# A change to a kernel

A Trainium2 kernel in raw Bass. Each change is traced through the code before it is run; then its result is given, and at the end why.

## The inputs

From the reference program:

~~~python
kernel_name = 'mk_audio_tower_d2_tok_aud1d768_r4_823f70'
~~~

The reference program's inputs, by name, type and shape:

~~~text
x: float32 [16, 40000]
L0_tok_mel_filters: float32 [40, 51]
L0_tok_dct: float32 [13, 40]
L0_tok_w_proj: float32 [13, 192]
L0_tok_b_proj: float32 [192]
L0_attn_w_qkv: float32 [192, 576]
L0_attn_w_proj: float32 [192, 192]
L0_attn_b_proj: float32 [192]
L0_ffn_Wr: float32 [192, 8]
L0_ffn_br: float32 [8]
L0_ffn_Wgu: float32 [8, 192, 384]
L0_ffn_bgu: float32 [8, 384]
L0_ffn_Wd: float32 [8, 192, 192]
L0_ffn_bd: float32 [8, 192]
L1_attn_w_qkv: float32 [576, 192]
L1_attn_b_qkv: float32 [576]
L1_attn_w_proj: float32 [192, 192]
L1_attn_b_proj: float32 [192]
L1_attn_projection: float32 [64, 16]
L1_ffn_router_w: float32 [16, 192]
L1_ffn_w1: float32 [192, 3072]
L1_ffn_w2: float32 [3072, 192]
~~~

## The kernel

This version passes the check below. Parts that the changes do not touch are left out, as marked.

~~~python
from contextlib import ExitStack
import numpy as np
import concourse.bass as bass
from concourse import mybir
F32 = mybir.dt.float32
ALU = mybir.AluOpType
ACT = mybir.ActivationFunctionType
AX = mybir.AxisListType
B = 16
P = 125
N = 2 * P
G = 2 * B
C = 192
HEADS = 12
DH = C // HEADS
VW = DH + 1
FRAME = 100
BINS = FRAME // 2 + 1
MELS = 40
MFCC = 13
TOPK = 100
E0 = 8
# ... lines 23 to 25 left out
M = 64
EPS_LN = 1e-5
EPS_LOG = 1e-6
EPS_RELU = 1e-3
ALPHA = 1.702
LIMIT = 7.0
BIG = 3.0e38
CH = 2 * N
NCH = B * N // CH
ROUNDS = (TOPK + 7) // 8
WINDOW = 16
AIM = TOPK - WINDOW // 2 - 0.5
GUESS = 0.2833 / 2.7
FULL = 1024.0
SHIFT = (WINDOW - 0.5) / 2
EDGE = (WINDOW / 2) ** 2 - ((WINDOW - 1) / 2) ** 2
SLOPE = 1.0 / (2.7 * 193.2)
FAR = 4096.0
UH = 4
UT = 2 * UH
UNITS = 3 * B
UB = 6
class Chain:
    def __init__(self, eng, sem):
        self.eng, self.sem, self.k = eng, sem, 0
    def start(self):
        self.eng.sem_clear(self.sem)
        self.k = 0
    def mark(self, ins):
        self.k += 1
        ins.then_inc(self.sem, 1)
    def settle(self):
        if self.k:
            self.wait()
    def wait(self, but=0):
        self.eng.wait_ge(self.sem, self.k - but)
    def link(self, ins):
        self.mark(ins)
        self.wait()
def ge(eng, sem, value):
    if isinstance(value, int) and value <= 0:
        return
    eng.wait_ge(sem, value)
def batches(eng, body):
    body(0, 0, True, False)
    body(1, 1, False, False)
    with eng.Fori(2, B - 2, 2) as i:
        body(i, 0, False, False)
        body(i + 1, 1, False, False)
    body(B - 2, 0, False, False)
    body(B - 1, 1, False, True)
def unit(b, g, p, k):
    n = g - k
    bb, gg, pp = b + n // 3, n % 3, (p + n // 3) % 2
    if isinstance(bb, int) and not 0 <= bb < B:
        return None
    return bb, gg, pp, 3 * bb + gg, 3 * pp + gg
def qk_slot(u):
    return u[4] % 2
n_par = qk_slot
X_AT = 40
LG_AT = 41
COMB_AT = 46
UP_AT = 47
DOWN_AT = UP_AT + 3
END_AT = UP_AT + 15
CN_AT = END_AT + 3
CX_AT = CN_AT + 1
CQ_AT = CX_AT + 1
CF_AT = CQ_AT + 2
CC_AT = CF_AT + 6
CO_AT = CC_AT + 1
CT_AT = CO_AT + 1
CP_AT = CT_AT + 1
CEND_AT = CP_AT + 1
SLOTS = 12 * (B - 1) + CEND_AT + 1
GUS, DNS = 3, 4
RING = 4
def slots():
    for T in range(SLOTS):
        yield T, T // 12, T // 4 % 3, T % 4, T // 12 % 2
def at_slot(T, offset):
    b, rest = divmod(T - offset, 12)
    return b if rest == 0 and 0 <= b < B else None
def m0_at(T, offset):
    b, t = divmod(T - offset, 12)
    return (b, t) if 0 <= b < B else None
def has(b):
    return not isinstance(b, int) or 0 <= b < B
def build(nc, d, out):
    with ExitStack() as ctx:
        def sb(name, shape):
            return ctx.enter_context(nc.sbuf_tensor(name, shape, F32))
        def sem(name):
            return ctx.enter_context(nc.semaphore(name))
        bank = [ctx.enter_context(nc.psum_tensor(f"bank{i}", [128, 512], F32)) for i in range(8)]
# ... lines 122 to 128 left out
        at = [0]
        def phase():
            at[0] = 0
        def own(shape, area=arena):
            n = int(np.prod(shape[1:]))
            at[0] += n
            assert at[0] <= area.shape[1], (at[0], area.shape)
            v = area[0:shape[0], at[0] - n:at[0]]
            names = "abcde"[:len(shape) - 1]
            if len(names) == 1:
                return v
            sizes = {k: x for k, x in zip(names, shape[1:])}
            return v.rearrange(f"p ({' '.join(names)}) -> p {' '.join(names)}", **sizes)
# ... lines 142 to 153 left out
        sums = [sb(f"sums{i}", [P, 2, 6]) for i in range(3)]
# ... lines 155 to 157 left out
        mv = [sb(f"mv{i}", [P, G, 2]) for i in range(4)]
        std = sb("std", [P, G, 1])
        rstd = [sb(f"rstd{i}", [P, G, 1]) for i in range(4)]
        xn = sb("xn", [P, 2, 2, 256])
        xT = sb("xT", [128, 2, 2, N])
# ... lines 163 to 174 left out
        T_LO, Y_LO, T_HI, Y_HI = range(4)
# ... lines 176 to 194 left out
        side = ctx.enter_context(nc.sbuf_tensor("side", [P, 2, 3 * UT], mybir.dt.int32))
        lost = ctx.enter_context(nc.sbuf_tensor("lost", [1, 1], mybir.dt.int32))
        badi = ctx.enter_context(nc.sbuf_tensor("badi", [1, 1], mybir.dt.int32))
# ... lines 198 to 219 left out
        rows = nc.dram_tensor("comb_rows", [2, E0, N], F32, kind="Internal").ap()
# ... lines 221 to 238 left out
        loaded = {n: sem("ld_" + n) for n in ("tok", "a", "b", "c", "d")}
# ... lines 240 to 279 left out
        ring_set = [sem(f"ring_set{i}") for i in range(RING)]
        up_ps = [sem("up_ps0"), sem("up_ps1")]
        gate_set, u_set, tanh_set = sem("gate_set"), sem("u_set"), sem("tanh_set")
        gc_set, act_set = sem("gc_set"), sem("act_set")
        gelu_set = sem("gelu_set")
        hid_set = [sem("hid_set0"), sem("hid_set1")]
        down_ps = [sem("down_ps0"), sem("down_ps1")]
        stored = [sem("stored_even"), sem("stored_odd")]
        cq_ps, cq_set = sem("cq_ps"), sem("cq_set")
        cv_ps, cv_set = sem("cv_ps"), sem("cv_set")
        f_ps, f_set = sem("f_ps"), sem("f_set")
        ctx_ps, ctx_set = sem("ctx_ps"), sem("ctx_set")
        co_ps = sem("co_ps")
        block = ctx.enter_context(nc.Block())
        LOADS = {
            "tok": ["dct", "wtok", "dft", "mel2"],
            "a": ["iota", "ident", "a_qk", "a_v", "a_p"],
            "b": ["b_r", "b_bg", "b_bu", "b_bd"],
            "c": ["c_qk", "c_v", "c_bd", "c_p"],
            "d": ["d_r", "d_1", "d_2"],
        }
        n_loads = {k: 16 * len(v) for k, v in LOADS.items()}
        n_loads["tok"] += 32
        n_loads["c"] += 48
        MO = {0: dict(ph=1, E=E0, load="b"), 1: dict(ph=3, E=E1, load="d")}
        def ring_value(b, s):
            return 64 * b + (16, 32, 64)[s // RING]
        @block.sync
        def _(sp):
            def load_up(n):
                ge(sp, up_ps[0], n + 1 - GUS)
                s = n % 12
                for i, name in enumerate(("b_g", "b_u")):
                    sp.dma_start(wgu[:, n % GUS, i, :, :],
                                 d[name][:, :, 128 * s:128 * s + 128]).then_inc(wgu_set[n % GUS], 16)
            def load_down(n):
                ge(sp, down_ps[0], n + 1 - DNS)
                sp.dma_start(wdn[:, n % DNS, :], d["b_d"][:, n % 12, :]).then_inc(wdn_set[n % DNS], 16)
            def spread_rows(b):
                dr = rows[b % 2]
                sp.wait_ge(ct_set[0], b + 1)
                ge(sp, gc_set, 12 * (b - 1))
                sp.dma_start(dr, combT[0:E0, b % 2, :]).then_inc(row_set[0], 16)
                sp.wait_ge(row_set[0], 16 * (b + 1))
                for s in range(T0):
                    n = 12 * b + s
                    ge(sp, gc_set, n + 1 - RING)
                    dst = ring[:, s % RING, :]
                    if s < E0:
                        sp.dma_start(dst, dr[s:s + 1, :].to_broadcast([128, N])).then_inc(ring_set[s % RING], 16)
                    else:
                        for lo in (0, 1):
                            e = 2 * (s - E0) + lo
                            sp.dma_start(dst[64 * lo:64 * lo + 64, :],
                                         dr[e:e + 1, :].to_broadcast([64, N])).then_inc(ring_set[s % RING], 16)
                    if n + 2 < 12 * B:
                        load_up(n + 2)
                    if n + 1 < 12 * B:
                        load_down(n + 1)
            sp.dma_start(frames, d["frames"]).then_inc(loaded["tok"], 16)
            for k in ("tok", "a", "b", "c", "d"):
                if k == "d":
                    load_up(0)
                    load_up(1)
                    load_down(0)
                    for b in range(B):
                        spread_rows(b)
                    sp.wait_ge(h_set["B"], B)
                if k == "tok":
                    sp.dma_start(mel_tok[MELS:MELS + 1, :], d["btok"]).then_inc(loaded["tok"], 16)
                for name in LOADS[k]:
                    sp.dma_start(w[name][:], d[name]).then_inc(loaded[k], 16)
                if k == "c":
                    bias, of = w["c_bqk"], d["c_bqk"]
                    sp.dma_start(bias[:, 0:4], of).then_inc(loaded[k], 16)
                    sp.dma_start(bias[64:128, 4:8], of[0:64, :]).then_inc(loaded[k], 16)
                    sp.dma_start(bias[0:64, 4:8], of[64:128, :]).then_inc(loaded[k], 16)
        @block.gpsimd
        def _(pool):
            pool.memset(lge, 1.0)
            pool.memset(ones_col[:], 1.0)
            pool.memset(c_log[:], EPS_LOG)
            pool.memset(c_ln[:], EPS_LN)
            pool.memset(vaug[:], 1.0)
            pool.memset(vc[:], 1.0)
            pool.memset(cbd[:], 0.0)
            pool.memset(lg[:], -BIG)
            pool.memset(carrier[0:1, 1:4], 0.0)
            pool.memset(t8[:], -BIG).then_inc(consts_set, 1)
            def spread(b, p):
                pool.wait_ge(row_set[1], (b + 1) * 16)
                ge(pool, hid_set[1], (b - 1) * 12)
                pool.tensor_tensor(carrier[0:1, 1:2], carrier[0:1, 2:3], carrier[0:1, 2:3], ALU.add)
                ins = pool.partition_broadcast(cbcs[:, p, :, :].rearrange("q e n -> q (e n)"), crows)
                ins.then_inc(bc_set, 1)
            def body(b, p, first, last):
                if first:
                    spread(0, 0)
                if not last:
                    spread(b + 1, 1 - p)
            batches(pool, body)
        @block.tensor
        def _(pe):
            ident = w["ident"]
            def two_k(dst, lhs, rhs):
                for t in (0, 1):
                    ins = pe.matmul(dst, lhs(t), rhs(t), start=t == 0, stop=t == 1)
                return ins
            def transposes(src, dst):
                for t in (0, 1):
                    for half in (0, 1):
                        ins = pe.transpose(dst[:, t * N + half * P:t * N + half * P + P],
                                           src[:, half, 128 * t:128 * t + 128], ident[0:P, 0:P])
                return ins
            def x_transpose(ph, b, p, src=None):
                pe.wait_ge(xn_set[ph], b + 1)
                transposes(xn[:, p, :, :] if src is None else src, bank[0]).then_inc(xt_ps[ph], 1)
            def token_major(dst, b, p, wt, n, src=xT):
                for half in (0, 1):
                    ins = two_k(dst[0:P, half * n:half * n + n],
                                lambda t: src[:, p, t, half * P:half * P + P],
                                lambda t: wt[:, t, :])
                return ins
            pe.wait_ge(loaded["tok"], n_loads["tok"])
            pe.wait_ge(consts_set, 1)
            pe.matmul(bank[5][0:MELS, 0:C], w["dct"][:], w["wtok"][:],
                      start=True, stop=True).then_inc(w_tok_ps, 1)
            for c in range(NCH + 2):
                if c < NCH:
                    ge(pe, sq_set, c - 1)
                    pe.matmul(bank[c % 2][0:2 * BINS, 0:CH], w["dft"][:],
                              frames[:, c * CH:(c + 1) * CH], start=True, stop=True).then_inc(dft_ps, 1)
                if 1 <= c <= NCH:
                    k = c - 1
                    pe.wait_ge(sq_set, k + 1)
                    ge(pe, log_set, k)
                    pe.matmul(bank[4][0:MELS, 0:CH], w["mel2"][:], sq[:, k % 2, :],
                              start=True, stop=True).then_inc(mel_ps, 1)
                if c >= 2:
                    k = c - 2
# ... lines 420 to 427 left out
                    ins.then_inc(tok_ps, 1)
            pe.wait_ge(loaded["a"], n_loads["a"])
            pe.wait_ge(under_set, 1)
            def a_qk(u):
                b, g, p, n, _ = u
                pe.wait_ge(xt_set[0], b + 1)
                ge(pe, qk_set, n)
                ge(pe, bad_read, n - 5)
                for i in (0, 1):
                    ins = two_k(bank[1][:, i * N:(i + 1) * N],
                                lambda t: w["a_qk"][:, t, g, i, :],
                                lambda t: xT[:, p, t, :])
                ins.then_inc(qk_ps, 1)
            def a_v(b, p):
                pe.wait_ge(xt_set[0], min(b + 2, B))
                token_major(bank[0], b, p, w["a_v"], C).then_inc(v_ps, 1)
            def a_scores(u, s):
                n = u[3]
                if s == 0:
                    pe.wait_ge(qk_set, n + 1)
                ge(pe, s_set, UH * n + s)
                r = 32 * s
                for half in (0, 1):
                    ins = pe.matmul(bank[2][0:P, half * (N + 1):(half + 1) * (N + 1)],
                                    qk[r:r + DH, qk_slot(u), 0, half * P:half * P + P],
                                    qk[r:r + DH, qk_slot(u), 1, :], start=True, stop=True)
                ins.then_inc(s_ps, 1)
            def a_flag(n):
                pe.wait_ge(bad_set, n + 1)
                ge(pe, bad_read, n)
                pe.wait_ge(qk_set, min(n + 6, UNITS))
                pe.matmul(bank[1][0:1, 2 * N:2 * N + 1], bad[:], ones_col[0:P, :],
                          start=True, stop=True).then_inc(bad_ps, 1)
            def a_pt(u, s):
                n = u[3]
                pe.wait_ge(p_set, UH * n + s + 1)
                ge(pe, pt_set, UH * n + s)
                for kh in (0, 1):
                    for half in (0, 1):
                        ins = pe.transpose(
                            bank[3][0:P, kh * N + half * P:kh * N + half * P + P],
                            p_sb[:, s % 2, half, kh * P:kh * P + P], ident[0:P, 0:P])
                ins.then_inc(pt_ps, 1)
            def a_pv(u, s):
# ... lines 472 to 482 left out
                ins.then_inc(pv_ps, 1)
            def o_transpose(k, b, dst):
                pe.wait_ge(o_set[k], b + 1)
                transposes(o_sb[:], dst).then_inc(ot_ps[k], 1)
            def project(k, b, dst, wp):
                pe.wait_ge(ot_set[k], b + 1)
                for half in (0, 1):
                    ins = two_k(dst[0:P, half * C:(half + 1) * C],
                                lambda t: oT[:, t, half * P:half * P + P],
                                lambda t: wp[:, t, :])
                ins.then_inc(proj_ps[k], 1)
            def a_proj(b):
                project(0, b, bank[0], w["a_p"])
            def route(m, b, p):
                E = MO[m]["E"]
                pe.wait_ge(xt_set[MO[m]["ph"]], b + 1)
                if m == 0:
                    token_major(bank[0], b, p, w["b_r"], E, xTb).then_inc(lg_ps[0], 1)
                else:
                    ge(pe, ct_set[1], b)
                    token_major(bank[4], b, p, w["d_r"], E).then_inc(lg_ps[1], 1)
            def comb_transpose(m, b, p):
                pe.wait_ge(comb_set[m], b + 1)
                E = MO[m]["E"]
                for half in (0, 1):
                    ins = pe.transpose(bank[4 * m][0:E, 64 + half * P:64 + half * P + P],
                                       comb[:, half, 0:E], ident[0:P, 0:P])
                ins.then_inc(ct_ps[m], 1)
            def m0_up(b, s):
                n = 12 * b + s
                pe.wait_ge(wgu_set[n % GUS], 32 * (n // GUS + 1))
                ge(pe, u_set, n)
                for i in (0, 1):
                    ins = two_k(bank[5][:, i * N:(i + 1) * N],
                                lambda t: wgu[:, n % GUS, i, t, :], lambda t: xTb[:, b % 2, t, :])
                ins.then_inc(up_ps[0], 1)
            def m0_down(b, s):
                D = bank[6]
# ... lines 521 to 536 left out
            def c_qk(b, i):
                if i == 0:
                    pe.wait_ge(xt_set[2], b + 1)
                    ge(pe, h_set["C"], b)
                else:
                    pe.wait_ge(cq_set, 4 * b + 2)
                for tile in (0, 1):
                    at = (0, 128, C, 256)[2 * i + tile]
                    ins = two_k(bank[7][:, tile * N:(tile + 1) * N],
                                lambda t: w["c_qk"][:, t, at:at + 128], lambda t: xTc[:, t, :])
                ins.then_inc(cq_ps, 1)
            def c_v(b):
                pe.wait_ge(xt_set[2], b + 1)
                pe.wait_ge(bad_read, min(3 * b + 13, UNITS))
                for half in (0, 1):
                    ins = two_k(bank[1][0:P, half * C:half * C + C],
                                lambda t: xTc[:, t, half * P:half * P + P], lambda t: w["c_v"][:, t, :])
                ins.then_inc(cv_ps, 1)
            def c_feature(b, u):
# ... lines 556 to 559 left out
                F = bank[7]
# ... lines 561 to 575 left out
            def c_ctx(b):
                pe.wait_ge(f_set, 6 * b + 6)
                pe.wait_ge(cv_set, b + 1)
                for t in range(HEADS // 2):
                    for half in (0, 1):
                        ins = pe.matmul(bank[7][:, t * 2 * VW:(t + 1) * 2 * VW],
                                        kp[:, half, 128 * t:128 * t + 128],
                                        vc[:, half, 2 * t:2 * t + 2, :],
                                        start=half == 0, stop=half == 1)
                ins.then_inc(ctx_ps, 1)
            def c_out(b):
                pe.wait_ge(ctx_set, b + 1)
                for half in (0, 1):
                    for t in range(HEADS // 2):
                        at = (half * HEADS + 2 * t) * VW
                        ins = pe.matmul(bank[7][0:P, at:at + 2 * VW],
                                        qp[:, t, half * P:half * P + P], cbd[:, t, :],
                                        start=True, stop=True)
                ins.then_inc(co_ps, 1)
            x_transpose(0, 0, 0)
            a_qk(unit(0, 0, 0, 0))
            pe.wait_ge(loaded["b"], n_loads["b"])
            pe.wait_ge(loaded["c"], n_loads["c"])
            pe.wait_ge(bd2_set, 1)
            for T, i, g, s, p in slots():
# ... lines 601 to 629 left out
                if step:
# ... lines 631 to 633 left out
                    elif t < 8:
                        c_feature(b, t - 2)
                    elif t == 8:
                        c_ctx(b)
                    elif t == 9:
                        c_out(b)
                    elif t == 10:
                        o_transpose(1, b, bank[7])
                    else:
                        project(1, b, bank[7], w["c_p"])
                if was[0]:
                    a_pv(*was)
                b = at_slot(T, LG_AT)
                if b is not None:
                    route(0, b, b % 2)
                b = at_slot(T, CX_AT)
                if b is not None:
                    pe.wait_ge(dl_set[0], min(b + 3, B))
                    x_transpose(2, b, b % 2, xnb)
                if g == 1 and s == 3 and has(i + 1):
                    ge(pe, v_set, i)
                    ge(pe, dl_set[0], i - 2)
                    ge(pe, xt_set[2], i - 4)
                    x_transpose(0, i + 1, 1 - p)
                if g == 2 and s == 0 and has(i):
                    ge(pe, dl_set[0], i - 2)
                    a_v(i, p)
                if g == 2 and s == 3 and has(i - 2):
                    ge(pe, ct_set[0], i - 2)
                    pe.wait_ge(v_set, min(i + 1, B))
                    o_transpose(0, i - 2, bank[0])
                step = m0_at(T, UP_AT)
                if step:
                    m0_up(*step)
            def m1_up(b, p, s):
                ge(pe, gelu_set, 12 * b + s - 2)
                for i in (0, 1):
                    at = 128 * (2 * s + i)
                    ins = two_k(bank[1 + s % 3][:, i * N:(i + 1) * N],
                                lambda t: w["d_1"][:, t, at:at + 128], lambda t: xT[:, p, t, :])
                ins.then_inc(up_ps[1], 1)
            def m1_down(b, p, s):
                D = bank[5 + p]
                if s == 0:
                    ge(pe, h_set["D"], b - 1)
                pe.wait_ge(hid_set[1], 12 * b + s + 1)
                for i in (0, 1):
                    for half in (0, 1):
                        ins = pe.matmul(D[0:P, half * C:(half + 1) * C],
                                        hid[:, s % 2, i, half * P:half * P + P], w["d_2"][:, 2 * s + i, :],
                                        start=(s == 0 and i == 0 and half == 0),
                                        stop=(s == 11 and i == 1), skip_group_check=True)
                ins.then_inc(down_ps[1], 1)
            def moe():
                pe.wait_ge(loaded["d"], n_loads["d"])
                def body(b, p, first, last):
                    if first:
                        x_transpose(3, 0, 0)
                        route(1, 0, 0)
                        comb_transpose(1, 0, 0)
                    for s in range(12):
                        m1_up(b, p, s)
                        if s >= 2:
                            m1_down(b, p, s - 2)
                        elif not first:
                            m1_down(b - 1, 1 - p, 10 + s)
                        if not last:
                            if s == 1:
                                x_transpose(3, b + 1, 1 - p)
                            if s == 2:
                                route(1, b + 1, 1 - p)
                            if s == 6:
                                comb_transpose(1, b + 1, 1 - p)
                batches(pe, body)
                m1_down(B - 1, 1, 10)
                m1_down(B - 1, 1, 11)
            moe()
        @block.scalar
        def _(sc):
            sc.wait_ge(consts_set, 1)
            for c in range(NCH + 1):
                if c < NCH:
                    sc.wait_ge(dft_ps, c + 1)
                    ge(sc, mel_ps, c - 1)
                    sc.activation(sq[:, c % 2, :], bank[c % 2][0:2 * BINS, 0:CH],
                                  ACT.Square).then_inc(sq_set, 1)
                if c >= 1:
                    k = c - 1
                    sc.wait_ge(mel_ps, k + 1)
                    ge(sc, tok_ps, k - 1)
                    sc.activation(lge[0:MELS, k % 2, :], bank[4][0:MELS, 0:CH], ACT.Ln,
                                  bias=c_log[0:MELS, :]).then_inc(log_set, 1)
            def norm_std(ph):
                sc.wait_ge(stat_set[ph], B)
                sc.activation(std[:], mv[ph][:, :, 1:2], ACT.Sqrt, bias=c_ln[0:P, :]).then_inc(std_set[ph], 1)
            def x_copy(ph, b, p, users, dst=xT):
                sc.wait_ge(xt_ps[ph], b + 1)
                for s, v in users:
                    ge(sc, s, v)
                sc.copy(dst[:, p, 0, :], bank[0][:, 0:N])
                sc.copy(dst[:, p, 1, :], bank[0][:, N:2 * N]).then_inc(xt_set[ph], 1)
            def o_copy(k, b, src):
                sc.wait_ge(ot_ps[k], b + 1)
                if k == 0:
                    ge(sc, proj_ps[1], b - 3)
                else:
                    sc.wait_ge(proj_ps[0], min(b + 4, B))
                sc.copy(oT[:, 0, :], src[:, 0:N])
                sc.copy(oT[:, 1, :], src[:, N:2 * N]).then_inc(ot_set[k], 1)
            norm_std(0)
            def a_qk(u):
                n = u[3]
                sc.wait_ge(qk_ps, n + 1)
                ge(sc, s_ps, UH * (n - 1))
                sc.copy(qk[:, qk_slot(u), 0, 0:N], bank[1][:, 0:N])
                sc.activation(qk[:, qk_slot(u), 1, 0:N], bank[1][:, N:2 * N], ACT.Copy,
                              accum_out=qk[:, qk_slot(u), 1, N:N + 1]).then_inc(qk_set, 1)
            def a_v(b, p):
                sc.wait_ge(v_ps, b + 1)
                ge(sc, pv_ps, 12 * (b - 1))
                for half in (0, 1):
                    ins = sc.copy(vaug[:, p, half, :, 0:DH],
                                  bank[0][0:P, half * C:(half + 1) * C].rearrange("p (a d) -> p a d", a=HEADS))
                ins.then_inc(v_set, 1)
            def a_s(u, s):
                n, ub = u[3:]
                if s == 0:
                    ge(sc, p_set, UH * (n - 5))
                sc.wait_ge(s_ps, UH * n + s + 1)
                sc.copy(s_sb[:, ub, 2 * s:2 * s + 2, :].rearrange("p t n -> p (t n)"),
                        bank[2][0:P, 0:2 * (N + 1)]).then_inc(s_set, 1)
# ... lines 765 to 785 left out
            def a_pt(u, s):
                n = u[3]
                sc.wait_ge(pt_ps, UH * n + s + 1)
                ge(sc, pv_ps, UH * n + s - 1)
                sc.copy(pT[:, s % 2, :, :].rearrange("p g n -> p (g n)"),
                        bank[3][0:P, 0:2 * N]).then_inc(pt_set, 1)
            def a_exp(u, s):
                n, ub = u[3:]
                ge(sc, p_set, UH * n + s - 1)
                for half in (0, 1):
                    t = 2 * s + half
                    ins = sc.activation(e_sb[:, s % 2, half, :], s_sb[:, ub, t, 0:N], ACT.Exp,
                                        bias=nmx[:, ub, t:t + 1], scale=float(DH) ** -0.5)
                ins.then_inc(e_set, 1)
            x_copy(0, 0, 0, [])
            a_qk(unit(0, 0, 0, 0))
            def ct_copy(m, b, p):
                E = MO[m]["E"]
                sc.wait_ge(ct_ps[m], b + 1)
                ge(sc, row_set[m], 16 * (b - 1))
                if m == 0:
                    ge(sc, down_ps[0], 12 * (b - 1))
                sc.copy(combT[0:E, p, :], bank[4 * m][0:E, 64:64 + N]).then_inc(ct_set[m], 1)
            def send_row(b, p):
                sc.wait_ge(ct_set[1], b + 1)
                ge(sc, bc_set, b)
                sc.dma_start(crows, combT[0:E1, p, :]).then_inc(row_set[1], 16)
            def store(b, p):
                sc.wait_ge(h_set["D"], b + 1)
                sc.dma_start(out[b], osb[:, p, :, :]).then_inc(stored[p], 16)
            def r_exp(m, b):
                E = MO[m]["E"]
                sc.wait_ge(dl_set[m], b + 1)
                sc.activation(el[:, :, 0:E], dl[:, :, 0:E], ACT.Exp).then_inc(el_set[m], 1)
            def b_std(b):
                sc.wait_ge(stat_set[1], b + 1)
                ge(sc, rstd_set[1], b)
                sc.activation(std[:, 2 * b:2 * b + 2, :], mv[1][:, 2 * b:2 * b + 2, 1:2], ACT.Sqrt,
                              bias=c_ln[0:P, :]).then_inc(std_set[1], 1)
            def c_std(b):
                sc.wait_ge(stat_set[2], b + 1)
                sc.activation(std[:, 2 * b:2 * b + 2, :], mv[2][:, 2 * b:2 * b + 2, 1:2], ACT.Sqrt,
                              bias=c_ln[0:P, :]).then_inc(std_set[2], 1)
            def c_x_copy(b):
                sc.wait_ge(xt_ps[2], b + 1)
                ge(sc, cq_ps, 2 * b)
                ge(sc, cv_ps, b)
                sc.copy(xTc[:, 0, :], bank[0][:, 0:N])
                sc.copy(xTc[:, 1, :], bank[0][:, N:2 * N]).then_inc(xt_set[2], 1)
            def c_qk(b, i):
                sc.wait_ge(cq_ps, 2 * b + i + 1)
                ge(sc, f_ps, 6 * b)
                for tile in (0, 1):
                    sc.activation(qT[:, i, tile, :], bank[7][:, tile * N:(tile + 1) * N], ACT.Identity,
                                  bias=bhalf[:, (0, 1, 2, 7)[2 * i + tile]:(1, 2, 3, 8)[2 * i + tile]],
                                  scale=float(DH) ** -0.25).then_inc(cq_set, 1)
            def c_v(b):
                sc.wait_ge(cv_ps, b + 1)
                ge(sc, ctx_ps, b)
                for half in (0, 1):
                    ins = sc.copy(vc[:, half, :, 0:DH],
                                  bank[1][0:P, half * C:(half + 1) * C].rearrange("p (a d) -> p a d", a=HEADS))
                ins.then_inc(cv_set, 1)
            def m0_tanh(b, s):
                n = 12 * b + s
                sc.wait_ge(gate_set, n + 1)
                ge(sc, act_set, n - 1)
                sc.activation(tanh[:, s % 2, :], gate[:, s % 2, :], ACT.Tanh,
                              scale=ALPHA / 2).then_inc(tanh_set, 1)
            sc.wait_ge(bhalf_set, 1)
            for T, i, g, s, p in slots():
# ... lines 857 to 896 left out
                if b is not None:
                    x_copy(1, b, b % 2, [(up_ps[0], 12 * (b - 1))], xTb)
                b = at_slot(T, LG_AT + 1)
                if b is not None:
                    r_exp(0, b)
                if g == 1 and s == 3 and has(i + 1):
                    x_copy(0, i + 1, 1 - p, [(v_ps, i), (qk_ps, 3 * i)])
                b = at_slot(T, COMB_AT)
                if b is not None:
                    ct_copy(0, b, b % 2)
                step = m0_at(T, UP_AT + 1)
                if step:
                    m0_tanh(*step)
            def moe():
                norm_std(3)
                def body(b, p, first, last):
                    if first:
                        x_copy(3, 0, 0, [])
                        r_exp(1, 0)
                        ct_copy(1, 0, 0)
                        send_row(0, 0)
                    for s in range(12):
                        sc.wait_ge(up_ps[1], 12 * b + s + 1)
                        ge(sc, hid_set[1], 12 * b + s - 1)
                        sc.activation(gl[:, s % 2, :, :].rearrange("p i n -> p (i n)"),
                                      bank[1 + s % 3][:, 0:2 * N],
                                      ACT.Gelu_apprx_tanh).then_inc(gelu_set, 1)
                        if s == 9 and not first:
                            store(b - 1, 1 - p)
                        if not last:
                            if s == 1:
                                x_copy(3, b + 1, 1 - p, [(up_ps[1], 12 * b)])
                            if s == 3:
                                r_exp(1, b + 1)
                            if s == 6:
                                ct_copy(1, b + 1, 1 - p)
                                send_row(b + 1, 1 - p)
                batches(sc, body)
            moe()
            store(B - 1, 1)
            for p in (0, 1):
                sc.wait_ge(stored[p], 8 * B)
        @block.vector
        def _(dv):
            dv.memset(xn[:, :, :, C:256], 0.0)
            dv.memset(xnb[:, :, C:256], 0.0)
            dv.memset(o_sb[:, :, C:256], 0.0)
            dv.drain()
            dv.memset(xn[:, :, :, C:C + 1], 1.0)
            dv.memset(xnb[:, :, C:C + 1], 1.0)
            dv.memset(o_sb[:, :, C:C + 1], 1.0).then_inc(under_set, 1)
            dv.wait_ge(consts_set, 1)
            stats = Chain(dv, stat_step)
            def carry():
                dv.memset(carrier[0:1, 0:1], 0.0)
            def statistics(ph, b):
                for half in (0, 1):
                    stats.mark(dv.bn_stats(st6[:, half, :], hb[:, half, :]))
                stats.wait()
                for half in (0, 1):
                    stats.mark(dv.bn_aggr(mvb[:, half, :], st6[:, half, :]))
                stats.wait()
                dv.tensor_copy(mv[ph][:, bass.ds(2 * b, 2), :], mvb[:]).then_inc(stat_set[ph], 1)
            def norm_rstd(ph):
                dv.wait_ge(std_set[ph], 1)
                dv.reciprocal(rstd[ph][:], std[:]).then_inc(rstd_set[ph], 1)
                dv.wait_ge(rstd_set[ph], 1)
            def normalise(ph, b, p):
                ge(dv, xt_ps[ph], b - 1)
                for half in (0, 1):
                    g = 2 * b + half
                    ins = dv.tensor_scalar(xn[:, p, half, 0:C], h[:, g, :], mv[ph][:, g, 0:1],
                                           rstd[ph][:, g, :], ALU.subtract, ALU.mult)
                ins.then_inc(xn_set[ph], 1)
            def add_to_h(ph, b, acc, ready, value, hs):
                dv.wait_ge(ready, value)
                hv = h[:, 2 * b:2 * b + 2, :].rearrange("p g c -> p (g c)")
                dv.tensor_tensor(hv, hv, acc[0:P, 0:2 * C], ALU.add).then_inc(hs, 1)
                stats.start()
                dv.wait_ge(hs, b + 1)
                ge(dv, stat_set[ph], b)
                for half in (0, 1):
                    stats.mark(dv.bn_stats(sums[ph - 1][:, half, :], h[:, 2 * b + half, :]))
                stats.wait()
                for half in (0, 1):
                    ins = dv.bn_aggr(mv[ph][:, 2 * b + half, :], sums[ph - 1][:, half, :])
                ins.then_inc(stat_set[ph], 1)
            dv.wait_ge(w_tok_ps, 1)
            dv.tensor_copy(mel_tok[0:MELS, :], bank[5][0:MELS, 0:C]).then_inc(w_tok_set, 1)
            for k in range(NCH):
                dv.wait_ge(tok_ps, k + 1)
                for j in (0, 1):
                    stats.start()
                    stats.link(dv.tensor_copy(hb[:].rearrange("p g c -> p (g c)"), bank[6 + j][0:P, 0:2 * C]))
                    dv.tensor_copy(h[:, 4 * k + 2 * j:4 * k + 2 * j + 2, :], hb[:]).then_inc(tok_set, 1)
                    statistics(0, 2 * k + j)
            dv.wait_ge(loaded["b"], n_loads["b"])
            dv.wait_ge(loaded["c"], n_loads["c"])
            dv.tensor_scalar(bhalf[:], w["c_bqk"][:], float(DH) ** -0.25, None, ALU.mult).then_inc(bhalf_set, 1)
            dv.tensor_scalar(bup1[:], w["b_bu"][:], 1.0, None, ALU.add).then_inc(bup1_set, 1)
            dv.tensor_scalar(bd2[:], w["b_bd"][:], 2.0, None, ALU.mult).then_inc(bd2_set, 1)
            norm_rstd(0)
            flag = dv.alloc_register("flag")
            top, full = Chain(dv, top_step), Chain(dv, full_step)
            scale = float(DH) ** -0.5
            def a_steps(b, g, p):
# ... lines 1003 to 1010 left out
                begun = period - 1
                dv.wait_ge(start_set, min(begun, UNITS) if isinstance(b, int) else begun)
                ge(dv, step_set, period - 2)
                carry()
                top.settle()
                top.start()
                def flat(x):
                    return x.rearrange("p k t -> p (k t)")
# ... lines 1019 to 1038 left out
            def a_start_and_rank(u, r):
# ... lines 1040 to 1060 left out
                if u:
                    top.mark(dv.memset(end[:, Y_LO, :], FAR))
                    top.mark(dv.memset(end[:, Y_HI, :], -FAR))
                    top.wait(but=5 if r else 2)
                    top.mark(dv.scalar_tensor_tensor(way, s_sb[:, ub, :, N], -1.0 / N, mx, ALU.mult, ALU.add))
                if r:
                    top.wait(but=3 if u else 0)
                    top.mark(dv.tensor_scalar(tied[:, four + two:2 * four], tied[:, four:four + two], 0.0, None,
                                              ALU.is_equal, ALU.add, accum_out=ties[:]))
# ... lines 1070 to 1073 left out
                if u:
                    top.wait(but=3 if r else 0)
                    top.mark(dv.scalar_tensor_tensor(first, way, GUESS - 1.0, mx, ALU.mult, ALU.add))
                    top.mark(dv.tensor_scalar(nmx[:, ub, :], mx, -scale, None, ALU.mult))
                if r:
                    top.wait(but=2 if u else 0)
                    top.mark(dv.tensor_scalar(spots[:], places, limit, None, ALU.is_ge, ALU.add, accum_out=outside))
                if u:
                    top.wait(but=2 if r else 1)
                    top.mark(dv.scalar_tensor_tensor(end[:, T_LO, :], way, -FAR * SLOPE, first, ALU.mult, ALU.add))
                if r:
                    top.wait(but=1 if u else 0)
                    ge(dv, bad_ps, nr)
                    dv.scalar_tensor_tensor(bad[:], outside, FULL, ties[:],
                                            ALU.mult, ALU.add).then_inc(bad_set, 1)
                if u:
                    top.wait()
                    dv.scalar_tensor_tensor(end[:, T_HI, :], way, FAR * SLOPE, first,
                                            ALU.mult, ALU.add).then_inc(start_set, 1)
            def a_flag(u):
                n = u[3]
                dv.wait_ge(bad_ps, n + 1)
                dv.tensor_copy(badi[:], bank[1][0:1, 2 * N:2 * N + 1]).then_inc(bad_read, 1)
            def a_load_flag(u):
                dv.wait_ge(bad_read, u[3] + 1)
                dv.reg_load(flag, badi[0:1, 0:1])
# ... lines 1100 to 1127 left out
            def a_hot(u):
                m = n_par(u)
                top.settle()
                top.start()
                top.link(dv.tensor_tensor(hot[:], w["iota"][:].rearrange("p (o i) -> p o i", o=1).to_broadcast([P, UT, 16]),
                                          rank[:, m, :].rearrange("p (t o) -> p t o", o=1).to_broadcast([P, UT, 16]),
                                          ALU.is_equal))
# ... lines 1135 to 1151 left out
            def a_picked(u, s):
                top.wait()
                top.mark(dv.tensor_tensor(picked, hot[:, 2 * s - 2:2 * s + 2, :], m16, ALU.mult))
            def a_thresholds(u, s):
                top.wait()
                top.mark(dv.tensor_reduce(kth[:, 2 * s - 2:2 * s + 2], picked, AX.X, ALU.add))
            def a_keep(u, s):
                n, ub = u[3:]
                top.wait()
                dv.wait_ge(e_set, UH * n + s + 1)
                ge(dv, pt_ps, UH * n + s - 1)
                for half in (0, 1):
                    t = 2 * s + half
                    ins = dv.scalar_tensor_tensor(p_sb[:, s % 2, half, :], s_sb[:, ub, t, 0:N],
                                                  kth[:, t:t + 1], e_sb[:, s % 2, half, :],
                                                  ALU.is_ge, ALU.mult)
                ins.then_inc(p_set, 1)
            def divide(k, b, src, ready, value):
                dv.wait_ge(ready, value)
                if k == 0:
                    ge(dv, ot_ps[1], b - 3)
                else:
                    dv.wait_ge(ot_ps[0], min(b + 4, B))
                v = src[0:P, 0:2 * HEADS * VW].rearrange("p (g a w) -> p g a w", g=2, a=HEADS)
                dv.reciprocal(rsum[:], v[:, :, :, DH:VW]).then_inc(rsum_set[k], 1)
                dv.wait_ge(rsum_set[k], b + 1)
                dv.tensor_tensor(o_sb[:, :, 0:C].rearrange("p g (a d) -> p g a d", a=HEADS), v[:, :, :, 0:DH],
                                 rsum[:].to_broadcast([P, 2, HEADS, DH]),
                                 ALU.mult).then_inc(o_set[k], 1)
            normalise(0, 0, 0)
            top.start()
# ... lines 1183 to 1185 left out
            def router(m, b, steps):
                E = MO[m]["E"]
# ... lines 1188 to 1197 left out
                dv.tensor_tensor(dl[:, :, 0:E], lg[:, :, 0:E], r8[:, :, 0:1].to_broadcast([P, 2, E]),
                                 ALU.subtract).then_inc(dl_set[m], 1)
                for half in (0, 1):
                    steps.mark(dv.match_replace(rep[:, half, 0:16], best[:, half, :], lg[:, half, 0:16], BIG))
                steps.wait()
            def router_weights(m, b, steps):
                E = MO[m]["E"]
# ... lines 1205 to 1214 left out
                dv.tensor_tensor(comb[:, :, 0:E], em[:, :, 0:E],
                                 rden[:].to_broadcast([P, 2, E]), ALU.mult).then_inc(comb_set[m], 1)
            def b_normalise(b):
                dv.wait_ge(std_set[1], b + 1)
                ge(dv, xt_ps[1], b)
                ge(dv, xt_ps[2], b - 2)
                dv.reciprocal(rstd[1][:, 2 * b:2 * b + 2, :], std[:, 2 * b:2 * b + 2, :]).then_inc(rstd_set[1], 1)
                dv.wait_ge(rstd_set[1], b + 1)
                for half in (0, 1):
                    g = 2 * b + half
                    ins = dv.tensor_scalar(xnb[:, half, 0:C], h[:, g, :], mv[1][:, g, 0:1],
                                           rstd[1][:, g, :], ALU.subtract, ALU.mult)
                ins.then_inc(xn_set[1], 1)
            def c_normalise(b):
                dv.wait_ge(std_set[2], b + 1)
                dv.wait_ge(xt_ps[1], min(b + 3, B))
                dv.reciprocal(rstd[2][:, 2 * b:2 * b + 2, :], std[:, 2 * b:2 * b + 2, :]).then_inc(rstd_set[2], 1)
                dv.wait_ge(rstd_set[2], b + 1)
                for half in (0, 1):
                    g = 2 * b + half
                    ins = dv.tensor_scalar(xnb[:, half, 0:C], h[:, g, :], mv[2][:, g, 0:1],
                                           rstd[2][:, g, :], ALU.subtract, ALU.mult)
                ins.then_inc(xn_set[2], 1)
            def c_feature(b, u):
                dv.wait_ge(f_ps, 6 * b + u + 1)
                F = bank[7]
# ... lines 1241 to 1246 left out
                else:
                    if u == 3:
                        ge(dv, ctx_ps, b)
                    dst, src = kp[:, (u - 3) // 2, 0:512], F[0:P, 0:512]
                dv.tensor_scalar(dst, src, 0.0, EPS_RELU, ALU.max, ALU.add).then_inc(f_set, 1)
            def c_context(b):
                dv.wait_ge(ctx_ps, b + 1)
                ge(dv, co_ps, b)
                v = bank[7][:, 0:HEADS * VW].rearrange("q (t i w) -> q t i w", t=HEADS // 2, i=2)
                for i in (0, 1):
                    ins = dv.tensor_copy(cbd[64 * i:64 * i + 64, :, i * VW:(i + 1) * VW],
                                         v[64 * i:64 * i + 64, :, i, :])
                ins.then_inc(ctx_set, 1)
            def m0_first(b, s):
                n = 12 * b + s
                U = bank[5]
                dv.wait_ge(up_ps[0], n + 1)
                ge(dv, gc_set, n - 1)
                ge(dv, tanh_set, n - 1)
                dv.tensor_scalar(gate[:, s % 2, :], U[:, 0:N], w["b_bg"][:, s:s + 1], LIMIT,
                                 ALU.add, ALU.min).then_inc(gate_set, 1)
                ge(dv, hid_set[0], n - 1)
                dv.tensor_scalar(up[:, s % 2, :], U[:, N:2 * N], bup1[:, s:s + 1], LIMIT + 1.0,
                                 ALU.add, ALU.min).then_inc(u_set, 1)
            def m0_weigh(b, s):
                n = 12 * b + s
                dv.wait_ge(gate_set, n + 1)
                dv.wait_ge(ring_set[s % RING], ring_value(b, s))
                ge(dv, act_set, n - 1)
                dv.tensor_tensor(gc[:, s % 2, :], gate[:, s % 2, :], ring[:, s % RING, :],
                                 ALU.mult).then_inc(gc_set, 1)
            def m0_act(b, s):
                n = 12 * b + s
                dv.wait_ge(tanh_set, n + 1)
                dv.wait_ge(gc_set, n + 1)
                ge(dv, hid_set[0], n - 1)
                dv.scalar_tensor_tensor(act[:, s % 2, :], tanh[:, s % 2, :], 1.0, gc[:, s % 2, :],
                                        ALU.add, ALU.mult).then_inc(act_set, 1)
            def m0_hidden(b, s):
                n = 12 * b + s
                dv.wait_ge(act_set, n + 1)
                dv.wait_ge(u_set, n + 1)
                ge(dv, down_ps[0], n - 1)
                dv.scalar_tensor_tensor(hid0[:, s % 2, :], up[:, s % 2, :], 1.0 - LIMIT,
                                        act[:, s % 2, :], ALU.max, ALU.mult).then_inc(hid_set[0], 1)
            routing = Chain(dv, rt_step)
            for T, i, g, s, p in slots():
# ... lines 1294 to 1359 left out
            def m1_hidden(b, p, s):
                dv.wait_ge(gelu_set, 12 * b + s + 1)
                ge(dv, down_ps[1], 12 * b + s - 1)
                if s == 0:
                    dv.wait_ge(bc_set, b + 1)
                if s < 4:
                    c = cbcs[:, p, 2 * s:2 * s + 2, :]
                else:
                    c = cbcs[:, p, 4 + s:5 + s, :].to_broadcast([128, 2, N])
                dv.tensor_tensor(hid[:, s % 2, :, :], gl[:, s % 2, :, :], c, ALU.mult).then_inc(hid_set[1], 1)
            def finish(b, p):
                dv.wait_ge(down_ps[1], 12 * b + 12)
                ge(dv, stored[p], 8 * (b - p))
                dv.tensor_tensor(osb[:, p, :, :].rearrange("p g c -> p (g c)"),
                                 h[:, bass.ds(2 * b, 2), :].rearrange("p g c -> p (g c)"),
                                 bank[5 + p][0:P, 0:2 * C], ALU.add).then_inc(h_set["D"], 1)
            def moe():
                norm_rstd(3)
                steps = Chain(dv, rt_step)
                def body(b, p, first, last):
                    if first:
                        normalise(3, 0, 0)
# ... lines 1382 to 1397 left out
def _pack(a, bias=None):
    z = np.zeros((256, a.shape[1]), a.dtype)
    z[:a.shape[0]] = a
    if bias is not None:
        z[a.shape[0]] = bias
    return z.reshape(2, 128, -1).transpose(1, 0, 2)
def _dft():
    n = np.arange(FRAME)
    window = 0.54 - 0.46 * np.cos(2.0 * np.pi * n / (FRAME - 1))
    angle = 2.0 * np.pi * np.outer(n, np.arange(BINS)) / FRAME
    return [(f(angle) * window[:, None]).astype(np.float32) for f in (np.cos, np.sin)]
def _moe_order():
    e = np.arange(E0)[:, None] * C
    return np.concatenate([(e + np.arange(128)).ravel(), (e + np.arange(128, C)).ravel()])
def kernel(x, L0_tok_mel_filters, L0_tok_dct, L0_tok_w_proj, L0_tok_b_proj, L0_attn_w_qkv,
# ... lines 1413 to 1426 left out
    a["iota"] = np.tile(np.arange(16, dtype=np.float32), (P, 1))
# ... lines 1428 to 1461 left out
    for name, v in a.items():
        arrays["in_" + name] = np.ascontiguousarray(v)
        aps[name] = nc.dram_tensor("in_" + name, v.shape, F32, kind="ExternalInput").ap()
    y = nc.dram_tensor("out_h", (B, P, 2, C), F32, kind="ExternalOutput").ap()
# ... lines 1466 to 1469 left out
~~~

## The check

Each version is built for the chip and then run in the instruction-level simulator with its race detector on. The run must end, and the outputs must be finite and agree with the reference within bounds. A version can fail by a data race, a semaphore race, a deadlock, NaN or inf, wrong values, a read of memory that it has not written, or a refusal by the build. The simulator fills memory that was never written with NaN and refuses most reads of bytes that still belong to an earlier tile. The race detector takes semaphore waits and drains, with what follows from them, as order. Queue order serves between TensorE's matmuls and transposes, except in the row-tile case below; on another engine it does not order a compute instruction's write after an earlier compute instruction's read, whatever the distance. It also counts as data races, when nothing orders them, two engines on one PSUM bank and 32-partition quadrant, reads included; two matmuls from different row tiles of one tiling mode into one bank and quadrant; and two Pool instructions in which different Q7 cores both read or both write the same 16 partitions, the cores being counted from each operand's start partition. A wait on an engine's compute instruction covers its earlier compute instructions. Most reads of SBUF or PSUM bytes last written under another tensor's name are refused, padding included.

## Change 1, to the kernel above

~~~diff
--- before.py
+++ after.py
@@ -301,7 +301,10 @@
         n_loads = {k: 16 * len(v) for k, v in LOADS.items()}
         n_loads["tok"] += 32
         n_loads["c"] += 48
+        n_loads["d"] += 32
         MO = {0: dict(ph=1, E=E0, load="b"), 1: dict(ph=3, E=E1, load="d")}
+        def m1_bank(s):
+            return bank[(1, 2, 3, 7)[s % 4]]
         def ring_value(b, s):
             return 64 * b + (16, 32, 64)[s // RING]
         @block.sync
@@ -348,7 +351,15 @@
                 if k == "tok":
                     sp.dma_start(mel_tok[MELS:MELS + 1, :], d["btok"]).then_inc(loaded["tok"], 16)
                 for name in LOADS[k]:
-                    sp.dma_start(w[name][:], d[name]).then_inc(loaded[k], 16)
+                    if name == "d_1":
+                        dst, of = w["d_1"], d["d_1"]
+                        sp.dma_start(dst[:, 0, :], of[:, 0, :]).then_inc(loaded[k], 16)
+                        for lo in (0, 1):
+                            half = dst[64 * lo:64 * lo + 64, 1, :].rearrange("p (t x n) -> p t x n", x=2, n=256)
+                            sp.dma_start(half[:, :, lo, :], of[0:64, 1, :].rearrange(
+                                "p (t x n) -> p t x n", x=2, n=256)[:, :, lo, :]).then_inc(loaded[k], 16)
+                    else:
+                        sp.dma_start(w[name][:], d[name]).then_inc(loaded[k], 16)
                 if k == "c":
                     bias, of = w["c_bqk"], d["c_bqk"]
                     sp.dma_start(bias[:, 0:4], of).then_inc(loaded[k], 16)
@@ -665,13 +676,23 @@
                 step = m0_at(T, UP_AT)
                 if step:
                     m0_up(*step)
-            def m1_up(b, p, s):
-                ge(pe, gelu_set, 12 * b + s - 2)
-                for i in (0, 1):
-                    at = 128 * (2 * s + i)
-                    ins = two_k(bank[1 + s % 3][:, i * N:(i + 1) * N],
-                                lambda t: w["d_1"][:, t, at:at + 128], lambda t: xT[:, p, t, :])
-                ins.then_inc(up_ps[1], 1)
+            def m1_up(b, p, j):
+                ge(pe, gelu_set, 12 * b + 2 * j - 2)
+                X, Y = (m1_bank(2 * j + x) for x in (0, 1))
+                def product(U, x, i, k):
+                    tile = 4 * j + 2 * x + i
+                    lo = 0 if k == 0 else 64 * x
+                    hi = 128 if k == 0 else lo + 64
+                    return pe.matmul(U[:, i * N:(i + 1) * N], w["d_1"][lo:hi, k, 128 * tile:128 * tile + 128],
+                                     xT[lo:hi, p, k, :], start=k == 0 and i == 0, stop=k == 1,
+                                     skip_group_check=True)
+                for U, x in ((X, 0), (Y, 1)):
+                    for i in (0, 1):
+                        product(U, x, i, 0)
+                product(X, 0, 0, 1)
+                product(Y, 1, 0, 1)
+                product(X, 0, 1, 1).then_inc(up_ps[1], 1)
+                product(Y, 1, 1, 1).then_inc(up_ps[1], 1)
             def m1_down(b, p, s):
                 D = bank[5 + p]
                 if s == 0:
@@ -691,18 +712,19 @@
                         x_transpose(3, 0, 0)
                         route(1, 0, 0)
                         comb_transpose(1, 0, 0)
-                    for s in range(12):
-                        m1_up(b, p, s)
-                        if s >= 2:
-                            m1_down(b, p, s - 2)
-                        elif not first:
-                            m1_down(b - 1, 1 - p, 10 + s)
+                    for j in range(6):
+                        m1_up(b, p, j)
+                        for s in (2 * j - 2, 2 * j - 1):
+                            if s >= 0:
+                                m1_down(b, p, s)
+                            elif not first:
+                                m1_down(b - 1, 1 - p, 12 + s)
                         if not last:
-                            if s == 1:
+                            if j == 0:
                                 x_transpose(3, b + 1, 1 - p)
-                            if s == 2:
+                            if j == 1:
                                 route(1, b + 1, 1 - p)
-                            if s == 6:
+                            if j == 3:
                                 comb_transpose(1, b + 1, 1 - p)
                 batches(pe, body)
                 m1_down(B - 1, 1, 10)
@@ -919,7 +941,7 @@
                         sc.wait_ge(up_ps[1], 12 * b + s + 1)
                         ge(sc, hid_set[1], 12 * b + s - 1)
                         sc.activation(gl[:, s % 2, :, :].rearrange("p i n -> p (i n)"),
-                                      bank[1 + s % 3][:, 0:2 * N],
+                                      m1_bank(s)[:, 0:2 * N],
                                       ACT.Gelu_apprx_tanh).then_inc(gelu_set, 1)
                         if s == 9 and not first:
                             store(b - 1, 1 - p)
@@ -967,6 +989,9 @@
                     g = 2 * b + half
                     ins = dv.tensor_scalar(xn[:, p, half, 0:C], h[:, g, :], mv[ph][:, g, 0:1],
                                            rstd[ph][:, g, :], ALU.subtract, ALU.mult)
+                    if ph == 3:
+                        ins = dv.tensor_scalar(xn[:, p, half, C:256], h[:, g, 128:C], mv[ph][:, g, 0:1],
+                                               rstd[ph][:, g, :], ALU.subtract, ALU.mult)
                 ins.then_inc(xn_set[ph], 1)
             def add_to_h(ph, b, acc, ready, value, hs):
                 dv.wait_ge(ready, value)
~~~

### Trace

1. The hunks in order.
   - `n_loads["d"] += 32`: the count waited for on `loaded["d"]`.
   - `m1_bank(s)`: banks 1, 2, 3, 7 by `s % 4`, formerly `bank[1 + s % 3]`.
   - The sync load of `d_1`: one DMA becomes three. `k = 1` rows 0 to 63 of the source go to partitions 0:64 or 64:128, by column block.
   - `m1_up(b, p, j)`: two hidden steps per call, K = 128 for `k = 0` and K = 64 row tiles for `k = 1`; touches `up_ps[1]`, `gelu_set`, `xT` and `w["d_1"]`.
   - The PE `moe` body: six trips of j, with transpose, route and comb transpose re-placed.
   - The scalar Gelu reads `m1_bank(s)`.
   - `normalise` for phase 3: fills `xn[:, p, half, C:256]` with a second copy of channels 128 to 191.

2. Load count. `LOADS["d"]` has three names, so 48. `d_1` now issues 1 + 2 DMAs, so five DMAs post 80, and `n_loads["d"]` is 48 + 32 = 80. PE waits `pe.wait_ge(loaded["d"], n_loads["d"])` for the full total, so every piece has landed.

3. Is each weight byte that is read also written? The last tile is 4·5 + 2 + 1 = 23, so there are 24 tiles, 3072 columns, or t = 6 blocks of 512. For j = 0, x = 0, tiles 0 and 1 are columns 0 to 255; x = 1 gives 256 to 511. For j = 5, x = 1, tiles 22 and 23 are columns 2816 to 3071, which is t = 5, x = 1. The load writes `half[:, :, lo, :]` at partitions `64 * lo`, and `product` reads `lo = 64 * x`, hi = lo + 64, in the same columns. The other half of `k = 1` is neither written nor read. `k = 0` is loaded whole. The DMA's partitions come from dim 0 on the SBUF side, as the Trainium skill requires.

4. Does `xT` hold the right rows for x = 1? `transposes` takes columns `128 * t` to +128 of `xn`. With t = 1, columns 128:192 land on partitions 0:64 and columns 192:256 on 64:128. Phase 3 writes `h[:, g, 128:C]`, 64 wide, into `C:256`, also 64 wide, with the same mean and `rstd`. So partitions 64:128 of `xT[:, p, 1, :]` are the same 64 channels, and each K = 64 product sums channels 128 to 191.

5. Who still expects the 1.0 at column C in phase 3? `token_major(bank[4], b, p, w["d_r"], E)` uses all 128 rows of t = 1, and `_pack` leaves zeros after row 63 there unless a bias is given. `d_1` drops source row 64 likewise. Whether either carries a bias is decided in `kernel`, whose lines are left out. The printed M1 path adds no bias of its own: Gelu has none and `finish` adds only `h` and the bank. With no bias the router multiplies finite values by zeros. This stays an open risk, without a printed fault.

6. Ordering of the new DVE writes. The `.then_inc(xn_set[ph], 1)` sits on the last instruction, which covers the three before it. Reuse of `xn` slot p waits `ge(dv, xt_ps[ph], b - 1)`: batch 2 waits for one phase 3 transpose, that of batch 0. The start-up memsets of `C:256` precede `norm_rstd(3)`, which waits on `std_set[3]`; ScalarE posts that after `stat_set[3]` reaches B, a DVE increment later than the memsets. PE's phase 0 reads of `xn` lie ahead of that chain too, through the attention results that feed `h`. All operands start at partition 0.

7. PSUM accumulation flags. For one pair: X i = 0 has `start`, clearing the bank's bits; X i = 1 has none and overwrites clear columns 250 to 499; Y the same. The `k = 1` products then add. M is 128, so all quadrants are covered. Columns end at 500, within 512. This is the Trainium skill's idiom of `first_mm` on only the first matmul in a bank, with disjoint columns.

8. Can two row tiles meet in one bank? X is s = 2j, so banks 1 and 3, always rows 0:64; Y is s = 2j + 1, so banks 2 and 7, always rows 64:128. Neither bank sees the other's 64-row tile. The `k = 0` matmul of the same bank is full-array, another tiling mode that overlaps those rows, so the counted conflict does not arise. The Trainium skill states that MATMULs start and complete in program order, so the `k = 1` add follows its `k = 0`.

9. `up_ps[1]`: X's last product increments, then Y's. Gelu s = 0 waits for 1, and X i = 0, `k = 1` precedes X's marked product in the same row tile. Increments come from one engine in order, so value 2j + 1 means X and 2j + 2 means Y. `x_copy(3, b + 1)` waits `up_ps[1]` at 12·b, after all twelve steps of batch b − 1, which last read that `xT` slot.

10. Bank reuse. Pair j writes the banks of steps 2j − 4 and 2j − 3, and waits `gelu_set` at 12b + 2j − 2. For b = 0, j = 2: value 2, so Gelus 0 and 1 are done, freeing banks 1 and 2. For b = 2, j = 0: 22, so step 21 is done. For b = 15, j = 5: 188, so local steps 0 to 7 are done, freeing banks 1 and 2 for steps 8 and 9's successors; pair 10, 11 uses banks 3 and 7, last used by 6 and 7. Since 12 is a multiple of 4, batches join cleanly.

11. Is bank 7 free when M1 starts? Its last user is phase C: `project(1, ..., bank[7])`, read by DVE in an addition that precedes the phase 3 statistics. `x_transpose(3, 0, 0)` waits `xn_set[3]`, behind `std_set[3]`, behind `stat_set[3]` at B. Inside M1, the transposes use bank 0, `m1_down` uses 5 and 6, and route and comb use 4. There is no second user.

12. Deadlock, pair j. PE's `m1_up(j)` needs Gelu 2j − 3; that needs `hid_set` for 2j − 5, which needs down 2j − 7, issued earlier. Down 2j − 2 needs hidden 2j − 2, which needs up 2j − 2 (just issued) and down 2j − 4. Down 2j − 1 needs Gelu 2j − 1, which needs hidden 2j − 3. The chain always points back.

13. The moved calls. `x_transpose` still follows downs 10 and 11 of the previous batch. `route` now also follows down 1, which needs hidden 1. ScalarE blocks on `r_exp` only after Gelu 3, and Gelu 3 needs only hidden 1. `comb_transpose` follows down 5; ScalarE's `ct_copy` comes after Gelu 6, so hidden 5 can run. The DVE place of `router` and `router_weights` in the `moe` body is left out; a DVE router ahead of hidden 1 would stall, but no printed line puts it there. After the last batch, `m1_down(B - 1, 1, 10)` and 11 remain as before.

14. Operand legality. Both operands of a `k = 1` product start at partition 0 or 64 with 64 rows, matching row tile positions. Output is fp32 from partition 0, 250 columns.

15. Weighing. No printed line yields a fault. The riskiest access is the Y product on rows 64:128, closed by the shifted `d_1` load with count 80, the duplicated `C:256` columns and the split of banks by row tile. What remains is a bias hidden in `d_1` or `d_r`, and the unprinted DVE order. The forecast is that the version passes.

Verdict before the run: it passes the check (chance of passing: 77 in 100).

### Result

The version passed the check. It also gave the right result on a Trainium2 chip.

## Why change 1 passed

A near version failed with a data race:

~~~text
PsumBankConflict: PSUM bank conflict (core 0): PE WRITE(bank1) and the earlier PE WRITE(bank1) both use PSUM bank 1, partitions 0-31, and nothing orders them: the earlier instruction is PE instruction #4753 and engine PE is only synchronized with PE instructions through #4745. PSUM collision: two Tensor Engine matmuls from different row tiles (stationary operands at SBUF partitions 64 and 0, tiling mode 64x128) write the same PSUM bank quadrant (partitions 0-127 and 0-127) without ordering. The PE array runs different row tiles of one tiling mode concurrently; on trn2 this is NRT error 1004 (PSUM_COLLISION) at 4 or more fp32 columns per matmul and silently wrong sums at 1-2 columns.
[cut]
~~~

From that version to this one:

~~~diff
--- before.py
+++ after.py
@@ -356,7 +356,7 @@
                         sp.dma_start(dst[:, 0, :], of[:, 0, :]).then_inc(loaded[k], 16)
                         for lo in (0, 1):
-                            half = dst[64 * lo:64 * lo + 64, 1, :].rearrange("p (t i n) -> p t i n", i=2, n=128)
+                            half = dst[64 * lo:64 * lo + 64, 1, :].rearrange("p (t x n) -> p t x n", x=2, n=256)
                             sp.dma_start(half[:, :, lo, :], of[0:64, 1, :].rearrange(
-                                "p (t i n) -> p t i n", i=2, n=128)[:, :, lo, :]).then_inc(loaded[k], 16)
+                                "p (t x n) -> p t x n", x=2, n=256)[:, :, lo, :]).then_inc(loaded[k], 16)
                     else:
                         sp.dma_start(w[name][:], d[name]).then_inc(loaded[k], 16)
@@ -682,5 +682,5 @@
                 def product(U, x, i, k):
                     tile = 4 * j + 2 * x + i
-                    lo = 0 if k == 0 else 64 * i
+                    lo = 0 if k == 0 else 64 * x
                     hi = 128 if k == 0 else lo + 64
                     return pe.matmul(U[:, i * N:(i + 1) * N], w["d_1"][lo:hi, k, 128 * tile:128 * tile + 128],
@@ -690,7 +690,7 @@
                     for i in (0, 1):
                         product(U, x, i, 0)
+                product(X, 0, 0, 1)
                 product(Y, 1, 0, 1)
-                product(X, 0, 1, 1)
-                product(X, 0, 0, 1).then_inc(up_ps[1], 1)
+                product(X, 0, 1, 1).then_inc(up_ps[1], 1)
                 product(Y, 1, 1, 1).then_inc(up_ps[1], 1)
             def m1_down(b, p, s):
~~~

The easiest place to break is the pair of K = 64 products that finish each bank. Two row tiles of one tiling mode run concurrently on the PE array, and queue order does not cover two of them writing one bank and quadrant. The line that keeps this right is `lo = 0 if k == 0 else 64 * x`: x also selects the bank. Every `k == 1` product of X reads rows 0:64 and lands in bank 1 or 3, and every one of Y reads rows 64:128 and lands in bank 2 or 7.

The near version had `64 * i`. Its `product(X, 0, 1, 1)` used rows 64:128 and the next line, `product(X, 0, 0, 1)`, rows 0:64, both into X. With even j, X is bank 1. The message reports stationary operands at partitions 64 and 0 in bank 1, mode 64x128; those two adjacent lines are likely the pair, since it names no source line. Disjoint columns did not help, because the conflict is counted by bank and quadrant.

The rule stands in the message and in the Trainium skill's PSUM page. The load agrees with the new tiling: `"p (t x n) -> p t x n", x=2, n=256` puts each x's 256 columns on the rows that `product` reads, and phase 3 copies channels 128 to 191 into `C:256`, so rows 64:128 of `xT` hold them too.

The trace in hindsight. Step 8 decided it, with steps 3 and 4 for the data.

Step 10 is false in "freeing banks 1 and 2 for steps 8 and 9's successors": value 188 at b = 15, j = 5 covers local Gelus 0 to 7, which frees banks 3 and 7 (steps 6 and 7); banks 1 and 2 then belong to steps 8 and 9, not yet covered. Its next clause has the right pair.

Step 12 is false in "up 2j − 2 (just issued)": `m1_up(j)` issues steps 2j and 2j + 1; step 2j − 2 came from the call before.

Steps 5 and 13 rested on left-out lines. The pass settles both for this check: no bias that matters was lost, and the DVE order does not hang.

To carry over. When a matmul is split into row tiles that share the PE array, check for each PSUM bank and quadrant that only one row tile of that tiling mode writes it without synchronization, since disjoint columns and issue order do not protect it.
